# A change to a kernel

A Trainium2 kernel in Tile for eight cores. Each change is traced through the code before it is run; then its result is given, and at the end why.

## The inputs

From the reference program:

~~~python
kernel_name = 'mk_recurrent_d1_jaxref_r8_281d79'
~~~

The reference program's inputs, by name, type and shape, before any split over the cores:

~~~text
L0_attn_x: bfloat16 [16, 256, 128]
L0_attn_Wq: bfloat16 [128, 128]
L0_attn_Aq: bfloat16 [128, 8]
L0_attn_Bq: bfloat16 [8, 128]
L0_attn_Wk: bfloat16 [128, 128]
L0_attn_Ak: bfloat16 [128, 8]
L0_attn_Bk: bfloat16 [8, 128]
L0_attn_Wv: bfloat16 [128, 128]
L0_attn_Av: bfloat16 [128, 8]
L0_attn_Bv: bfloat16 [8, 128]
L0_attn_Wp: bfloat16 [128, 128]
L0_ffn_W1: bfloat16 [8, 128, 512]
L0_ffn_b1: bfloat16 [8, 512]
L0_ffn_W2: bfloat16 [8, 512, 128]
L0_ffn_b2: bfloat16 [8, 128]
L0_ffn_Wr: bfloat16 [128, 8]
L0_ffn_br: bfloat16 [8]
~~~

## The kernel

This version passes the check below.

~~~python
import contextlib
import numpy as np
import ml_dtypes
import concourse.bass as bass
import concourse.tile as tile
from concourse import mybir
from concourse.libnrt import PhysicalAddress, get_dma_mask_from_physical, logical_to_physical_core_id
BF = mybir.dt.bfloat16
F16 = mybir.dt.float16
F32 = mybir.dt.float32
ACTF = mybir.ActivationFunctionType
OP = mybir.AluOpType
AX = mybir.AxisListType
NEG = -1.0e30
MROW = 11
MSC = 64.0
CAP = 128
def input_shard_spec():
    return {"L0_attn_x": (("core_a", "core_b", "hbm"), None, None)}
def _bc(ap, axis, n):
    shape = list(ap.shape)
    shape[axis] = n
    return ap.broadcast_to(shape)
def _consts():
    ident = np.eye(128)
    k = np.arange(32)[:, None]
    c = np.arange(32)[None, :]
    u = np.arange(224)[None, :]
    tri1 = np.where((c > k) | (k == 31), NEG, 0.0)
    win1 = np.where(k == 31, u < 96, (u - 96 == k)).astype(np.float64)
    tri2 = np.where((k > c) | (k == 0), NEG, 0.0)
    win2 = np.where(k == 0, u >= 128, (u - 96 == k)).astype(np.float64)
    mc = np.tile(np.concatenate([tri1, tri2, win1, win2], axis=1), (4, 1))
    jt = np.zeros((128, 256))
    for p in range(128):
        if p % 32 in (8, 9, 10):
            jt[p] = np.arange(256)
        if p % 32 == MROW:
            jt[p] = MSC
    start = 2.0 ** (-(2.0 ** (-(4 - 3))))
    slopes = [np.float32(start * start**i) for i in range(16)]
    al = np.zeros((128, 4), np.float32)
    for g in range(4):
        for r in range(4):
            s = np.float32(slopes[4 * g + r])
            for k in range(3):
                part = np.float32(s.astype(ml_dtypes.bfloat16))
                al[32 * r + 8 + k, g] = -part
                s = np.float32(s - part)
    rank = np.tile(8.0 - np.arange(8), (128, 1))
    base = np.tile(float(CAP) * np.arange(8), (128, 1))
    before = np.arange(128)[:, None] < np.arange(128)[None, :]
    p = np.arange(128)[:, None]
    slot = np.concatenate([p + CAP * np.arange(8), CAP * p, CAP * p + CAP, 0 * p + CAP * np.arange(9)], axis=1)
    return (
        np.concatenate([ident, al, rank, base], axis=1).astype(ml_dtypes.bfloat16),
        np.concatenate([jt, mc, before], axis=1).astype(ml_dtypes.bfloat16),
        np.arange(8 * CAP)[None, :].astype(np.float16),
        slot.astype(np.float32),
    )
def kernel(tc, ins, outs):
    nc = tc.nc
    x_d = ins["L0_attn_x"]
    out = outs[0]
    ca_np, cb_np, ci_np, cs_np = _consts()
    ca_d = nc.inline_tensor(ca_np, name="ca")
    cb_d = nc.inline_tensor(cb_np, name="cb")
    ci_d = nc.inline_tensor(ci_np, name="ci")
    cs_d = nc.inline_tensor(cs_np, name="cs")
    with (
        tc.sbuf_pool(name="s", bufs=1) as s,
        tc.sbuf_pool(name="w", bufs=2) as w,
        tc.psum_pool(name="pa", bufs=2) as pa,
        tc.psum_pool(name="pf", bufs=1) as pf,
        tc.psum_pool(name="pg", bufs=1) as pg,
        tc.psum_pool(name="py", bufs=1) as py,
        tc.psum_pool(name="pm", bufs=1) as pm,
    ):
        x = s.tile([128, 2, 2, 128], BF, name="x")
        ca = s.tile([128, 148], BF, name="ca")
        cb = s.tile([128, 896], BF, name="cb")
        ci = s.tile([128, 8 * CAP], F16, name="ci")
        cs = s.tile([128, 19], F32, name="cs")
        la = s.tile([128, 3, 32], BF, name="la")
        lb = s.tile([128, 128], BF, name="lb")
        wqkv = s.tile([128, 3, 128], BF, name="wqkv")
        wp = s.tile([128, 128], BF, name="wp")
        wr = s.tile([128, 8], BF, name="wr")
        br = s.tile([128, 8], BF, name="br")
        b1 = s.tile([128, 512], BF, name="b1")
        cst = s.tile([128, 128], BF, name="cst")
        nots = s.tile([128, 512], F16, name="nots")
        w1 = s.tile([128, 8, 512], BF, name="w1")
        w2 = s.tile([128, 8, 4, 128], BF, name="w2")
        nc.vector.memset(la[:], 0.0)
        with tc.manual_schedule(engines={mybir.EngineType.SP, mybir.EngineType.Activation}):
            nc.sync.dma_start(out=x[:], in_=x_d[:, :, :].rearrange("b (p c) d -> p b c d", c=2))
            tiny = s.tile([128, 4], F32, name="tiny")
            tiny3 = s.tile([128, 4], F32, name="tiny3")
            nc.vector.memset(tiny[:], 1.0)
            nc.scalar.activation(tiny3[:], tiny[:], ACTF.Exp)
            nc.sync.dma_start(out=ca[:], in_=ca_d[:, :])
            for i, n in enumerate("qkv"):
                (nc.scalar, nc.scalar, nc.sync)[i].dma_start(out=la[:, i, 0:8], in_=ins["L0_attn_A" + n][:, :])
                nc.gpsimd.dma_start(out=lb[32 * i : 32 * i + 8, :], in_=ins["L0_attn_B" + n][:, :])
            for i, n in enumerate("qkv"):
                (nc.scalar, nc.sync, nc.sync)[i].dma_start(out=wqkv[:, i], in_=ins["L0_attn_W" + n][:, :])
            nc.sync.dma_start(out=wr[:], in_=ins["L0_ffn_Wr"][:, :])
            nc.sync.dma_start(out=cb[:], in_=cb_d[:, :])
            nc.sync.dma_start(out=br[:], in_=_bc(ins["L0_ffn_br"][:].unsqueeze(0), 0, 128))
            nc.sync.dma_start(out=ci[:], in_=_bc(ci_d[:, :], 0, 128))
            nc.sync.dma_start(out=cs[:], in_=cs_d[:, :])
            nc.sync.dma_start(out=wp[:], in_=ins["L0_attn_Wp"][:, :])
            for h in range(2):
                es = slice(4 * h, 4 * h + 4)
                nc.sync.dma_start(out=w1[:, es], in_=ins["L0_ffn_W1"][es].rearrange("e d h -> d e h"))
                nc.sync.dma_start(out=w2[:, es], in_=ins["L0_ffn_W2"][es].rearrange("e (p c) d -> p e c d", c=4))
        ident = ca[:, 0:128]
        alb = ca[:, 128:132]
        rank = ca[:, 132:140]
        base = ca[:, 140:148]
        before = cb[:, 768:896]
        jt = cb[:, 0:256]
        tri = cb[:, 256:320].rearrange("p (m c) -> p m c", m=2)
        win = cb[:, 320:768].rearrange("p (m u) -> p m u", m=2)
        mhalf = s.tile([128, 4], F32, name="mhalf")
        wz = s.tile([128, 512], BF, name="wz")
        ones = s.tile([128, 128], BF, name="ones")
        every = [s.tile([128, 7, 256], BF, name=f"every{b}") for b in range(2)]
        nc.vector.memset(wz[:], 0.0)
        nc.gpsimd.memset(mhalf[:], -0.5)
        tiny2 = s.tile([128, 4], F32, name="tiny2")
        nc.gpsimd.tensor_tensor(tiny2[:], mhalf[:], mhalf[:], OP.mult)
        psel = s.tile([128, 16, 32], BF, name="psel")
        nc.vector.memset(psel[:], 0.0)
        nc.vector.memset(ones[:], 1.0)
        nc.vector.memset(every[0][:], 0.0)
        nc.vector.memset(every[1][:, 3:7], 0.0)
        nc.gpsimd.tensor_copy(psel[:, :, 0:8], ident.rearrange("p (h d) -> p h d", d=8))
        psel = psel[:].rearrange("p h d -> p (h d)")
        nm = [s.tile([128, 128], BF, name=f"nm{i}") for i in range(2)]
        v1 = s.tile([128, 4, 16, 9], F16, name="v1")
        pz = py.tile([128, 512], F32, name="pz", tag="y")
        def pre(n):
            for _ in range(n):
                nc.tensor.matmul(pz[:], wz[:, 0:128], wz[:], start=True, stop=True)
        pre(6)
        al = s.tile([128, 4], F32, name="al")
        st = s.tile([128, 4, 6], F32, name="st")
        mv = s.tile([128, 4, 2], F32, name="mv")
        ve = s.tile([128, 4], F32, name="ve")
        rstd = s.tile([128, 4], F32, name="rstd")
        xn = s.tile([128, 4, 128], F16, name="xn")
        xc = x[:].rearrange("p b c d -> p (b c) d")
        aT = s.tile([96, 128], BF, name="aT")
        xT = s.tile([128, 4, 128], BF, name="xT")
        we = s.tile([128, 3, 128], F16, name="we")
        wqT = s.tile([128, 512], F16, name="wqT")
        wkT = s.tile([128, 512], F16, name="wkT")
        wvT = s.tile([128, 128], F16, name="wvT")
        xnT = s.tile([128, 2, 256], F16, name="xnT")
        xnT2 = xnT[:].rearrange("d b t -> d (b t)")
        wpT = s.tile([128, 128], BF, name="wpT")
        mcs = s.tile([128, 4, 8], F32, name="mcs")
        lgc = s.tile([128, 4, 8], F32, name="lgc")
        lmx = s.tile([128, 4], F32, name="lmx")
        eqm = s.tile([128, 4, 8], F32, name="eqm")
        idx = s.tile([128, 4], BF, name="idx")
        oh = s.tile([128, 4, 8], BF, name="oh")
        pc = s.tile([128, 4, 8], F32, name="pc")
        sid = s.tile([128, 4], F32, name="sid")
        sidh = s.tile([128, 4], F16, name="sidh")
        sidb = s.tile([128, 512], F16, name="sidb")
        flag = s.tile([128, 1], mybir.dt.int32, name="flag")
        qT = [s.tile([128, 2, 256], F16, name=f"qT{g}") for g in range(4)]
        kT = [s.tile([128, 2, 256], F16, name=f"kT{g}") for g in range(4)]
        with tc.manual_schedule(
            engines={mybir.EngineType.PE, mybir.EngineType.DVE, mybir.EngineType.Activation, mybir.EngineType.Pool}
        ):
            for c in range(4):
                nc.vector.bn_stats(st[:, c], xc[:, c])
            for c in range(4):
                nc.vector.bn_aggr(mv[:, c], st[:, c])
            nc.vector.tensor_scalar(ve[:], mv[:, :, 1], 1e-5, None, OP.add)
            nc.gpsimd.tensor_tensor(rstd[:], ve[:], mhalf[:], OP.pow)
            nc.vector.tensor_copy(al[:], alb)
            paT = pf.tile([96, 128], BF, name="paT", tag="f")
            nc.tensor.transpose(paT[:], la[:].rearrange("p n r -> p (n r)"), ident)
            nc.scalar.activation(aT[:], paT[:], ACTF.Copy, scale=2.0)
            pt = pg.tile([128, 4, 128], BF, name="pt", tag="g")
            for c in range(4):
                nc.tensor.transpose(pt[:, c], xc[:, c], ident)
            nc.scalar.copy(xT[:], pt[:])
            pab = pa.tile([128, 2, 512], F32, name="pab", tag="a")
            pav = pm.tile([128, 128], F32, name="pav", tag="m")
            for i in range(3):
                dst = pab[:, i, 0:128] if i < 2 else pav[:]
                nc.tensor.matmul(dst, aT[32 * i : 32 * i + 8, :], lb[32 * i : 32 * i + 8, :], start=True, stop=True)
            pre(2)
            nc.vector.tensor_tensor(we[:, 0:2], pab[:, :, 0:128], wqkv[:, 0:2], OP.add)
            pwq = pf.tile([128, 512], F32, name="pwq", tag="f")
            nc.tensor.matmul(pwq[:], we[:, 0], psel, start=True, stop=True)
            pwk = pg.tile([128, 512], F32, name="pwk", tag="g")
            nc.tensor.matmul(pwk[:], we[:, 1], psel, start=True, stop=True)
            prl = pa.tile([128, 2, 512], F32, name="prl", tag="a")
            rl = prl[:, 0, 0:40].rearrange("p (n e) -> p n e", e=8)
            for c in range(4):
                nc.tensor.matmul(rl[:, c], xT[:, c], wr[:], start=True, stop=True)
            nc.tensor.matmul(rl[:, 4], ones[:], wr[:], start=True, stop=True)
            nc.vector.tensor_tensor(mcs[:], _bc(mv[:, :, 0:1], 2, 8), _bc(rl[:, 4:5], 1, 4), OP.mult)
            for c in range(4):
                nc.vector.tensor_scalar(xn[:, c], xc[:, c], mv[:, c, 0:1], rstd[:, c : c + 1], OP.subtract, OP.mult)
            nc.vector.tensor_tensor(lgc[:], rl[:, 0:4], mcs[:], OP.subtract)
            nc.vector.tensor_tensor(we[:, 2], pav[:], wqkv[:, 2], OP.add)
            ptn0 = py.tile([128, 2, 128], F32, name="ptn0", tag="y")
            ptn1 = pm.tile([128, 2, 128], F32, name="ptn1", tag="m")
            for c in range(2):
                nc.tensor.matmul(ptn0[:, c], xn[:, c], ident, start=True, stop=True)
            nc.tensor.matmul(ptn1[:, 1], xn[:, 3], ident, start=True, stop=True)
            nc.tensor.matmul(ptn1[:, 0], xn[:, 2], ident, start=True, stop=True)
            nc.scalar.activation(wqT[:], pwq[:], ACTF.Copy, scale=1.0 / np.sqrt(8.0))
            nc.scalar.copy(wkT[:], pwk[:])
            nc.scalar.copy(xnT[:, 0].rearrange("d (p c) -> d p c", c=2), ptn0[:].rearrange("d c p -> d p c"))
            nc.vector.tensor_copy(xnT[:, 1].rearrange("d (p c) -> d p c", c=2), ptn1[:].rearrange("d c p -> d p c"))
            nc.vector.tensor_tensor(lgc[:], lgc[:], _bc(rstd[:].unsqueeze(2), 2, 8), OP.mult)
            nc.vector.tensor_tensor(lgc[:], lgc[:], _bc(br[:].unsqueeze(1), 1, 4), OP.add)
            nc.vector.tensor_reduce(lmx[:], lgc[:], axis=AX.X, op=OP.max)
            nc.gpsimd.memset(v1[:], 1.0)
            nc.gpsimd.memset(every[1][:, 0:3], 0.0)
            for i in range(2):
                nc.gpsimd.memset(nm[i][:], 0.0)
            nc.gpsimd.memset(b1[:], 0.0)
            nc.gpsimd.memset(cst[:], 0.0)
            nc.gpsimd.memset(nots[:], 1.0)
            def qk(g, bq, bk):
                pq = bq[0].tile([128, 512], F32, name="pq", tag=bq[1])
                pk = bk[0].tile([128, 512], F32, name="pk", tag=bk[1])
                nc.tensor.matmul(pq[:], wqT[:, g * 128 : g * 128 + 128], xnT2, start=True, stop=True)
                nc.tensor.matmul(pk[:], wkT[:, g * 128 : g * 128 + 128], xnT2, start=True, stop=g == 0)
                if g > 0:
                    nc.tensor.matmul(pk[:], ident, _bc(jt.unsqueeze(1), 1, 2), start=False, stop=True)
                nc.scalar.activation(
                    qT[g][:].rearrange("p b t -> p (b t)"), pq[:], ACTF.Identity, bias=al[:, g : g + 1]
                )
                return pk
            def kadd(g, pk):
                pkv = pk[:].rearrange("p (b t) -> p b t", b=2)
                if g == 0:
                    nc.vector.tensor_tensor(kT[g][:], pkv, _bc(jt.unsqueeze(1), 1, 2), OP.add)
                elif g < 3:
                    nc.scalar.copy(kT[g][:], pkv)
                else:
                    nc.vector.tensor_copy(kT[g][:], pkv)
            rankb = _bc(rank.unsqueeze(1), 1, 4)
            kadd(0, qk(0, (pf, "f"), (pg, "g")))
            nc.vector.tensor_tensor(eqm[:], lgc[:], _bc(lmx[:].unsqueeze(2), 2, 8), OP.is_equal)
            nc.vector.tensor_tensor(eqm[:], eqm[:], rankb, OP.mult)
            nc.vector.tensor_reduce(idx[:], eqm[:], axis=AX.X, op=OP.max)
            nc.vector.tensor_tensor(oh[:], rankb, _bc(idx[:].unsqueeze(2), 2, 8), OP.is_equal)
            pk1 = qk(1, (py, "y"), (pm, "m"))
            pwv = pa.tile([128, 2, 512], F32, name="pwv", tag="a")
            nc.tensor.matmul(pwv[:, 0, 0:128], we[:, 2], ident, start=True, stop=True)
            pwp = pwv[:, 1, 64:128].bitcast(BF)
            nc.tensor.transpose(pwp, wp[:], ident)
            nc.scalar.copy(wvT[:], pwv[:, 0, 0:128])
            nc.scalar.activation(wpT[:], pwp, ACTF.Copy, scale=0.5)
            kadd(1, pk1)
        nc.sync.dma_start(out=b1[0:8], in_=ins["L0_ffn_b1"][:, :])
        nc.sync.dma_start(out=cst[32:40], in_=ins["L0_ffn_b2"][:, :])
        sel = s.tile([128, 4, 8 * CAP], F16, name="sel")
        selT = s.tile([128, 8, 512], F16, name="selT")
        xg = s.tile([128, 8 * CAP], F16, name="xg")
        Y = s.tile([128, 8, 128], BF, name="Y")
        yacc = {}
        b1v = b1[:].rearrange("e (p c) -> e p c", c=4)
        def positions():
            pp = pf.tile([128, 5, 8], F32, name="pp", tag="f")
            nc.tensor.matmul(pp[:, 0:4], before, oh[:], start=True, stop=False, skip_group_check=True)
            for k in range(1, 5):
                nc.tensor.matmul(pp[:, k:5], ones[:], oh[:, 0 : 5 - k], start=False, stop=k == 4, skip_group_check=True)
            return pp
        def slots(pp):
            nc.vector.scalar_tensor_tensor(
                pc[:], pp[:, 0:4], CAP - 1.0, _bc(base.unsqueeze(1), 1, 4), OP.min, OP.add
            )
            nc.vector.tensor_reduce(flag[:], pp[:, 4], axis=AX.X, op=OP.max)
            nc.vector.tensor_tensor(pc[:], pc[:], oh[:], OP.mult)
        def slot_ids():
            nc.vector.tensor_reduce(sid[:], pc[:], axis=AX.X, op=OP.add)
            nc.vector.tensor_copy(sidh[:], sid[:])
        def bcast_slots():
            ps = pf.tile([128, 2, 2, 128], F32, name="psid", tag="f")
            for c in range(4):
                nc.tensor.matmul(
                    ps[:, c // 2, c % 2], _bc(sidh[:, c : c + 1], 1, 128), ident, start=True, stop=True
                )
            nc.scalar.copy(sidb[:].rearrange("d (b p c) -> d b c p", b=2, c=2), ps[:])
        def vproj():
            ps = pg.tile([128, 4, 128], F32, name="pv", tag="g")
            for c in range(4):
                nc.tensor.matmul(ps[:, c], xnT2[:, c * 128 : c * 128 + 128], wvT[:], start=True, stop=True)
            nc.scalar.copy(v1[:, :, :, 0:8], ps[:].rearrange("p c (h d) -> p c h d", d=8))
        def select(c):
            nc.vector.tensor_scalar(sel[:, c], ci[:], sid[:, c : c + 1], None, OP.is_equal)
        def selectT(eng, e):
            eng.tensor_scalar(selT[:, e], sidb[:], cs[:, e : e + 1], None, OP.is_equal)
        def absent():
            lt = w.tile([8, 512], F16, name="lt", bufs=1)
            nc.gpsimd.tensor_scalar(lt[:], sidb[0:8], cs[0:8, 8:9], None, OP.is_lt)
            nc.gpsimd.tensor_scalar(nots[0:8], sidb[0:8], cs[0:8, 9:10], None, OP.is_ge)
            nc.gpsimd.tensor_tensor(nots[0:8], nots[0:8], lt[:], OP.add)
        def gather(h):
            ps = (pf, pg)[h].tile([128, 512], F32, name="pxg", tag="fg"[h])
            cols = slice(512 * h, 512 * h + 512)
            for c in range(4):
                nc.tensor.matmul(ps[:], xn[:, c], sel[:, c, cols], start=c == 0, stop=c == 3)
            if h == 0:
                nc.scalar.copy(xg[:, cols], ps[:])
            else:
                nc.vector.tensor_copy(xg[:, cols], ps[:])
        hs = {}
        def up(e, act):
            ps = pf.tile([128, 4, 128], F32, name="ph", tag="f")
            w1v = w1[:, e].rearrange("d (p c) -> d p c", c=4)
            for c in range(4):
                nc.tensor.matmul(ps[:, c], w1v[:, :, c], xg[:, CAP * e : CAP * e + CAP], start=True, stop=False)
                nc.tensor.matmul(ps[:, c], b1v[:, :, c], _bc(ident[:, e : e + 1], 1, CAP), start=False, stop=True)
            h = w.tile([128, 4, 128], BF, name="h", bufs=3)
            if act:
                nc.scalar.activation(h[:], ps[:], ACTF.Relu)
            else:
                nc.vector.tensor_scalar(h[:], ps[:], 0.0, None, OP.max)
            hs[e] = h
        def down(e):
            q, i = divmod(e, 4)
            if i == 0:
                yacc["g"] = pg.tile([128, 4, 128], F32, name="pY", tag="g")
            ps = yacc["g"]
            for c in range(4):
                nc.tensor.matmul(ps[:, i], hs[e][:, c], w2[:, e, c], start=c == 0, stop=c == 3)
            if i == 3:
                nc.vector.tensor_copy(Y[:, 4 * q : 4 * q + 4], ps[:])
                nc.sync.dma_start(out=cst[4 * q : 4 * q + 4], in_=Y[CAP - 1 : CAP, 4 * q : 4 * q + 4])
        def unsort(e):
            if e == 0:
                yacc["y"] = py.tile([128, 512], F32, name="yT", tag="y")
            nc.tensor.matmul(yacc["y"][:], Y[:, e], selT[:, e], start=e == 0, stop=False)
        def consts():
            nc.tensor.matmul(yacc["y"][:], cst[:], nots[:], start=False, stop=True)
        def dense():
            yT = yacc["y"]
            nc.tensor.matmul(yT[:], wz[:, 0:128], wz[:], start=True, stop=False)
            with tc.For_i(0, 8) as e:
                ge = w.tile([128, 512], F16, name="ge", bufs=1)
                xm = w.tile([128, 512], F16, name="xm", bufs=1)
                lo, hi = cs[:, bass.ds(e + 10, 1)], cs[:, bass.ds(e + 11, 1)]
                nc.vector.tensor_scalar(ge[:], sidb[:], lo, None, OP.is_ge)
                nc.vector.scalar_tensor_tensor(ge[:], sidb[:], hi, ge[:], OP.is_lt, OP.mult)
                nc.vector.tensor_tensor(xm[:], ge[:], xnT2, OP.mult)
                w1v = w1[:, bass.ds(e, 1)].rearrange("d o (p c) -> d (o p) c", c=4)
                for c in range(4):
                    ps = pf.tile([128, 512], F32, name="phd", tag="f")
                    nc.tensor.matmul(ps[:], w1v[:, :, c], xm[:], start=True, stop=False)
                    nc.tensor.matmul(ps[:], b1v[:, :, c], _bc(ident[:, bass.ds(e, 1)], 1, 512), start=False, stop=True)
                    h = w.tile([128, 512], BF, name="hd", bufs=2)
                    nc.scalar.activation(h[:], ps[:], ACTF.Relu)
                    w2v = w2[:, bass.ds(e, 1), c].rearrange("d o p -> d (o p)")
                    nc.tensor.matmul(yT[:], w2v, h[:], start=False, stop=False, skip_group_check=True)
            nc.tensor.matmul(yT[:], cst[32:40], _bc(ones[32:40, 0:1], 1, 512), start=False, stop=True)
        mx = [s.tile([128, 4, 4, 3], F32, name=f"mx{b}") for b in range(2)]
        def rows(n):
            b, g, rr = n // 8, (n // 2) % 4, n % 2
            return b, g, rr
        def masks(S, k, r, m):
            rg = slice(32 * r, 32 * r + 32)
            for blk in range(4):
                dg = S[:, k].rearrange("p (n c) -> p n c", c=128)[:, 0:4:2, 32 * blk : 32 * blk + 32]
                yield dg, win[rg, m, 96 - 32 * blk : 224 - 32 * blk], _bc(tri[rg, m : m + 1], 1, 2)
        def s1(n):
            b, g, rr = rows(n)
            S = pa.tile([128, 2, 512], F32, name="S", tag="a")
            ops = []
            for k in range(2):
                r = 2 * rr + k
                q = qT[g][32 * r : 32 * r + MROW, b]
                kk = kT[g][32 * r : 32 * r + MROW, b]
                ops.append([
                    (S[:, k, 128:384], q[:, 128:256], kk[:, 0:256]),
                    (S[:, k, 0:128], q[:, 0:128], kk[:, 0:128]),
                    *masks(S, k, r, 0),
                ])
            return S, ops
        def emit(lists):
            for t, step in enumerate(zip(*lists)):
                for dst, lh, rh in step:
                    nc.tensor.matmul(dst, lh, rh, start=t == 0, stop=t == len(lists[0]) - 1, skip_group_check=True)
        def rowmax(n, S):
            b, g, rr = rows(n)
            nc.vector.tensor_reduce(
                mx[b][:, g, 2 * rr : 2 * rr + 2, :],
                S[:, :, 0:384].rearrange("p k (n c) -> p k n c", c=128),
                axis=AX.X,
                op=OP.max,
            )
        def fold(n):
            b, g, rr = rows(n)
            m = mx[b][:, g, 2 * rr : 2 * rr + 2]
            t = nm[n % 2]
            nc.vector.tensor_copy(t[:, 0:2], m[:, :, 0])
            nc.vector.tensor_tensor(t[:, 2:4], m[:, :, 1], m[:, :, 2], OP.max)
        mts = {}
        NDMA = 14
        sel4 = s.tile([128, 4], F16, name="sel4")
        nc.gpsimd.tensor_scalar(sel4[:], ident[:, 0:4], MSC, None, OP.mult)
        def fold_b(n):
            b, g, rr = rows(n)
            if "m" not in yacc:
                yacc["m"] = pm.tile([128, 512], F32, name="mall", tag="m")
            ps = yacc["m"][:, 384:448].bitcast(BF)
            nc.tensor.transpose(ps, nm[n % 2][:], ident)
            mt = w.tile([128, 128], F16, name="mT", bufs=4)
            nc.scalar.activation(mt[:], ps, ACTF.Copy, scale=-1.0 / MSC)
            if n < NDMA:
                p0 = 64 * rr + MROW
                for q in range(2):
                    nc.sync.dma_start(
                        out=qT[g][p0 : p0 + 33 : 32, b, 128 * q : 128 * q + 128], in_=mt[2 * q : 2 * q + 2, :]
                    )
            else:
                mts[n] = mt
        o = s.tile([128, 2, 2, 128], BF, name="o")
        oT = s.tile([128, 2, 256], BF, name="oT")
        pend = {}
        po = {}
        def s2(n):
            b, g, rr = rows(n)
            S = pa.tile([128, 2, 512], F32, name="S", tag="a")
            hi = MROW + 1 if n < NDMA else MROW
            ops = []
            for k in range(2):
                r = 2 * rr + k
                q = qT[g][32 * r : 32 * r + hi, b]
                kk = kT[g][32 * r : 32 * r + hi, b]
                ops.append([
                    (S[:, k, 0:256], kk[:, 0:128], q[:, 0:256]),
                    (S[:, k, 256:384], kk[:, 128:256], q[:, 128:256]),
                    *masks(S, k, r, 1),
                ])
            return S, ops
        def submax(n, S):
            if n >= NDMA:
                for k in range(2):
                    for blk in range(3):
                        c = k if blk == 0 else 2 + k
                        nc.tensor.matmul(
                            S[:, k, 128 * blk : 128 * blk + 128],
                            _bc(sel4[:, c : c + 1], 1, 128),
                            mts[n][:],
                            start=False,
                            stop=False,
                            skip_group_check=True,
                        )
        def probs(n, S):
            P = w.tile([128, 2, 384], F16, name="P", bufs=3)
            nc.scalar.activation(P[:], S[:, :, 0:384], ACTF.Exp)
            pend[n] = P
        def pv(n):
            b, g, rr = rows(n)
            P = pend.pop(n)
            if n % 8 == 0:
                po[b] = yacc["m"][:, 0:288].rearrange("p (q h d) -> p q h d", q=2, h=16)
            p = po[b]
            for k in range(2):
                hh = 4 * g + 2 * rr + k
                nc.tensor.matmul(p[:, 0, hh], P[:, k, 0:128], v1[:, 2 * b, hh], start=True, stop=True, skip_group_check=True)
                nc.tensor.matmul(p[:, 1, hh], P[:, k, 128:256], v1[:, 2 * b, hh], start=True, stop=False, skip_group_check=True)
                nc.tensor.matmul(p[:, 1, hh], P[:, k, 256:384], v1[:, 2 * b + 1, hh], start=False, stop=True, skip_group_check=True)
        def norm(b, h0, h1):
            p = po[b][:, :, h0:h1]
            rc = w.tile([128, 2, 16], F32, name="rc")
            r = rc[:, :, 0 : h1 - h0]
            nc.vector.reciprocal(r, p[:, :, :, 8])
            nc.vector.tensor_tensor(
                o[:, b].rearrange("p q (h d) -> p q h d", d=8)[:, :, h0:h1],
                p[:, :, :, 0:8],
                _bc(r.unsqueeze(3), 3, 8),
                OP.mult,
            )
        def norm_b(b):
            pt = (pf, pg)[b].tile([128, 2, 128], BF, name="poT", tag="fg"[b])
            for qb in range(2):
                nc.tensor.transpose(pt[:, qb], o[:, b, qb], ident)
            nc.vector.tensor_copy(oT[:, b], pt[:].rearrange("d q t -> d (q t)"))
        th = s.tile([128, 512], F32, name="th")
        gT = s.tile([128, 2, 256], BF, name="gT")
        gt = s.tile([128, 2, 2, 128], BF, name="gt")
        def gate():
            yT = yacc["y"]
            nc.scalar.activation(th[:], yT[:], ACTF.Tanh, scale=0.5)
            nc.vector.scalar_tensor_tensor(gT[:].rearrange("d b t -> d (b t)"), th[:], 1.0, yT[:], OP.add, OP.mult)
        def gate_b():
            pt = pg.tile([128, 2, 2, 128], BF, name="pgt", tag="g")
            for b in range(2):
                gv = gT[:, b].rearrange("d (p c) -> d p c", c=2)
                for c in range(2):
                    nc.tensor.transpose(pt[:, b, c], gv[:, :, c], ident)
            nc.vector.tensor_copy(gt[:], pt[:])
        res = s.tile([128, 2, 2, 128], BF, name="res")
        def final(b):
            ps = pf.tile([128, 2, 128], F32, name="pao", tag="f")
            ov = oT[:, b].rearrange("d (p c) -> d p c", c=2)
            for c in range(2):
                nc.tensor.matmul(ps[:, c], ov[:, :, c], wpT[:], start=True, stop=True)
            t = w.tile([128, 2, 128], BF, name="t")
            nc.vector.tensor_tensor(t[:], ps[:], gt[:, b], OP.mult)
            nc.vector.tensor_tensor(res[:, b], t[:], x[:, b], OP.add)
        def send(cc, b):
            for arm in tc.SwitchCoreId([mybir.EngineType.Pool], n=256):
                base = arm.logical - arm.logical % 8
                rank_ = arm.logical % 8
                phys0 = logical_to_physical_core_id(base, arm.node_id_4) % 128
                if rank_ == 0:
                    inc = 0
                    for r in range(1, 8):
                        ph = logical_to_physical_core_id(base + r, arm.node_id_4) % 128
                        inc += bin(get_dma_mask_from_physical(ph, phys0)).count("1")
                    if b == 0:
                        cc.wait_entry_barrier(synchronizes=[e[:] for e in every])
                    cc.wait_inc(cc.sems[b], inc, acquire=[every[b][:]])
                else:
                    me = int(arm) % 128
                    pa0 = PhysicalAddress.from_phys(phys0)
                    cc.remote_dma(
                        every[b][:, rank_ - 1],
                        res[:, b].rearrange("p c d -> p (c d)"),
                        remote_sem=cc.sems[b],
                        pid=pa0.pnc,
                        routing_id=pa0.rid,
                        dma_engine_mask=get_dma_mask_from_physical(me, phys0),
                    )
        SK = 3
        N = 16
        def warm(n, pool=None):
            tag = "y" if pool is None else "f" if pool is pf else "g"
            pz = (pool or py).tile([128, 512], F32, name="pzw", tag=tag)
            for _ in range(n):
                nc.tensor.matmul(pz[:], wz[:, 0:128], wz[:], start=True, stop=True)
        UNSORT = {10: (0,), 11: (1,), 12: (2, 3), 13: (4, 5), 14: (6, 7)}
        ENG = {mybir.EngineType.PE, mybir.EngineType.DVE, mybir.EngineType.Activation, mybir.EngineType.Pool}
        with tc.collective(replica_groups=[list(range(8))], shared_outs=[e[:] for e in every], sems=2) as cc:
            with contextlib.ExitStack() as part:
                part.enter_context(tc.manual_schedule(engines=ENG))
                for i in range(N):
                    j = i - SK
                    if i == 1:
                        Sa = S_1
                    else:
                        Sa, ops = s1(i)
                        Sb = None
                        if j >= 0:
                            Sb, ops2 = s2(j)
                            ops = ops + ops2
                        emit(ops)
                    if i == 0:
                        S_1, ops = s1(1)
                        emit(ops)
                        pp = positions()
                        warm(3)
                    if i == 2:
                        warm(2)
                    if i == N - 1:
                        probs(j, Sb)
                    if i >= 1:
                        fold_b(i - 1)
                    if i == 1:
                        warm(2)
                    if i == N - 1:
                        warm(3, pf)
                    rowmax(i, Sa)
                    if i == 0:
                        slots(pp)
                    if i == 1:
                        slot_ids()
                        select(0)
                    if i == 2:
                        select(2)
                    fold(i)
                    if 0 <= j < N - 1 - SK:
                        probs(j, Sb)
                    if i == 1:
                        select(1)
                        vproj()
                    if i == 2:
                        select(3)
                        bcast_slots()
                        kadd(2, qk(2, (py, "y"), (pg, "g")))
                        for e in range(8):
                            selectT(nc.gpsimd, e)
                        absent()
                    if i == 3:
                        gather(0)
                        kadd(3, qk(3, (py, "y"), (pg, "g")))
                    if i == 4:
                        gather(1)
                    if i == 8:
                        over = nc.values_load(flag[0:1, 0:1])
                    if 4 <= i < 12:
                        up(i - 4, True)
                    for e in UNSORT.get(i, ()):
                        unsort(e)
                    if 12 < i < N - 1:
                        warm(1, pf)
                    if j - 1 >= 0:
                        pv(j - 1)
                        if j - 1 == 7:
                            norm(0, 0, 16)
                        if j - 1 == 8:
                            norm_b(0)
                    if 5 <= i < 13:
                        down(i - 5)
                    if i == 14:
                        consts()
                        part.close()
                        with tc.If(over >= CAP):
                            dense()
                        part.enter_context(tc.manual_schedule(engines=ENG))
                    if i == 15:
                        gate()
                S14, ops = s2(14)
                emit(ops)
                fold_b(15)
                submax(14, S14)
                probs(14, S14)
                pv(12)
                norm(1, 0, 10)
                warm(1, pf)
                S13, ops = s2(13)
                emit(ops)
                probs(13, S13)
                gate_b()
                S15, ops = s2(15)
                emit(ops)
                submax(15, S15)
                probs(15, S15)
                pv(14)
                final(0)
                pv(13)
                warm(1, pg)
                pv(15)
                norm(1, 10, 16)
                norm_b(1)
                final(1)
            for b in range(2):
                send(cc, b)
        orow = out[:, :, :].rearrange("b (p c) d -> p b (c d)", c=2)
        nc.sync.dma_start(out=orow[:, 0:1], in_=res[:, 0:1].rearrange("p b c d -> p b (c d)"))
        nc.sync.dma_start(out=orow[:, 2:16:2], in_=every[0][:])
        nc.scalar.dma_start(out=orow[:, 1:2], in_=res[:, 1:2].rearrange("p b c d -> p b (c d)"))
        nc.scalar.dma_start(out=orow[:, 3:9:2], in_=every[1][:, 0:3])
        nc.sync.dma_start(out=orow[:, 9:16:2], in_=every[1][:, 3:7])
~~~

## The check

Each version is built for the chip and then run in the instruction-level simulator with its race detector on. The run must end, and the outputs must be finite and agree with the reference within bounds. A version can fail by a data race, a semaphore race, a deadlock, NaN or inf, wrong values, a read of memory that it has not written, or a refusal by the build. The simulator fills memory that was never written with NaN and refuses most reads of bytes that still belong to an earlier tile. Tile gives a tile its slot at its first write; tiles of one tag take their slots in the order in which the code first writes them, while other ready work may be reordered; a deadlock over slots is found when the kernel is built.

## Change 1, to the kernel above

~~~diff
--- before.py
+++ after.py
@@ -99,12 +99,17 @@
             tiny3 = s.tile([128, 4], F32, name="tiny3")
             nc.vector.memset(tiny[:], 1.0)
             nc.scalar.activation(tiny3[:], tiny[:], ACTF.Exp)
-            nc.sync.dma_start(out=ca[:], in_=ca_d[:, :])
+            A = [ins["L0_attn_A" + n] for n in "qkv"]
+            W = [ins["L0_attn_W" + n] for n in "qkv"]
+            nc.sync.dma_start(out=la[:, 0, 0:8], in_=A[0][:, :])
+            nc.scalar.dma_start(out=la[:, 2, 0:8], in_=A[2][:, :])
+            nc.sync.dma_start(out=la[:, 1, 0:8], in_=A[1][:, :])
+            nc.scalar.dma_start(out=ca[:], in_=ca_d[:, :])
+            nc.sync.dma_start(out=wqkv[:, 0], in_=W[0][:, :])
+            nc.sync.dma_start(out=wqkv[:, 1], in_=W[1][:, :])
+            nc.scalar.dma_start(out=wqkv[:, 2], in_=W[2][:, :])
             for i, n in enumerate("qkv"):
-                (nc.scalar, nc.scalar, nc.sync)[i].dma_start(out=la[:, i, 0:8], in_=ins["L0_attn_A" + n][:, :])
                 nc.gpsimd.dma_start(out=lb[32 * i : 32 * i + 8, :], in_=ins["L0_attn_B" + n][:, :])
-            for i, n in enumerate("qkv"):
-                (nc.scalar, nc.sync, nc.sync)[i].dma_start(out=wqkv[:, i], in_=ins["L0_attn_W" + n][:, :])
             nc.sync.dma_start(out=wr[:], in_=ins["L0_ffn_Wr"][:, :])
             nc.sync.dma_start(out=cb[:], in_=cb_d[:, :])
             nc.sync.dma_start(out=br[:], in_=_bc(ins["L0_ffn_br"][:].unsqueeze(0), 0, 128))
@@ -196,7 +201,7 @@
             for i in range(3):
                 dst = pab[:, i, 0:128] if i < 2 else pav[:]
                 nc.tensor.matmul(dst, aT[32 * i : 32 * i + 8, :], lb[32 * i : 32 * i + 8, :], start=True, stop=True)
-            pre(2)
+            pre(1)
             nc.vector.tensor_tensor(we[:, 0:2], pab[:, :, 0:128], wqkv[:, 0:2], OP.add)
             pwq = pf.tile([128, 512], F32, name="pwq", tag="f")
             nc.tensor.matmul(pwq[:], we[:, 0], psel, start=True, stop=True)
@@ -211,7 +216,6 @@
             for c in range(4):
                 nc.vector.tensor_scalar(xn[:, c], xc[:, c], mv[:, c, 0:1], rstd[:, c : c + 1], OP.subtract, OP.mult)
             nc.vector.tensor_tensor(lgc[:], rl[:, 0:4], mcs[:], OP.subtract)
-            nc.vector.tensor_tensor(we[:, 2], pav[:], wqkv[:, 2], OP.add)
             ptn0 = py.tile([128, 2, 128], F32, name="ptn0", tag="y")
             ptn1 = pm.tile([128, 2, 128], F32, name="ptn1", tag="m")
             for c in range(2):
@@ -251,6 +255,7 @@
                     nc.scalar.copy(kT[g][:], pkv)
                 else:
                     nc.vector.tensor_copy(kT[g][:], pkv)
+            nc.vector.tensor_tensor(we[:, 2], pav[:], wqkv[:, 2], OP.add)
             rankb = _bc(rank.unsqueeze(1), 1, 4)
             kadd(0, qk(0, (pf, "f"), (pg, "g")))
             nc.vector.tensor_tensor(eqm[:], lgc[:], _bc(lmx[:].unsqueeze(2), 2, 8), OP.is_equal)
~~~

### Trace

1. The diff, hunk by hunk.
 - Hunk 1a: the load of `ca` moves from the SP queue to the Activation queue, after the load of `la[:, 2, 0:8]`. Buffer `ca`, [128, 148] BF.
 - Hunk 1b: the three `la[:, i, 0:8]` loads change queue and order: i=0 on SP, i=2 on Activation, i=1 on SP.
 - Hunk 1c: the three `wqkv[:, i]` loads go to SP, SP, Activation instead of Activation, SP, SP.
 - Hunk 1d: the `lb` loads stay on GpSimd, alone in their loop. New Python names `A` and `W` hold input handles.
 - Hunk 2: `pre(2)` becomes `pre(1)`, one filler matmul fewer into `pz` (pool `py`, tag "y").
 - Hunks 3 and 4: `nc.vector.tensor_tensor(we[:, 2], pav[:], wqkv[:, 2], OP.add)` leaves its place before `ptn0`/`ptn1` and goes after the definition of `kadd`, before `rankb`. It touches `we[:, 2]` (SBUF), `pav` (pool `pm`, tag "m") and `wqkv[:, 2]`.

2. Hunks 1a to 1c. Is any byte lost or loaded from the wrong tensor? `A[0]`, `A[1]`, `A[2]` are `L0_attn_Aq`, `Ak`, `Av`, written to `la` indices 0, 1, 2. `W[0..2]` go to `wqkv` indices 0, 1, 2. Each of the seven destinations is written once, as before. All are plain bf16 loads from SP or Activation, where the Trainium skill's DMA page places plain transfers. The names `A` and `W` are not used elsewhere; `w`, `w1` and `wp` are different names. This closes.

3. Does the zeroing of `la` still precede the loads? `nc.vector.memset(la[:], 0.0)` stands before the block, and each load of `la[:, i, 0:8]` overlaps it as a write after a write, which Tile tracks and gives a semaphore wait. The transpose of `la` reads all three slices and depends on all three loads. No order between the SP and Activation queues is needed, because the destinations are disjoint. Closed.

4. Does `ca` on the Activation queue create a cycle? Ahead of it on Activation stand the `tiny3` Exp, which needs only the memset of `tiny`, and the `la[:, 2]` load, which needs only the memset of `la`. Neither needs `ca`. The readers of `ca` (`psel` copy, `al` copy, transposes) come later. On Activation the first compute that needs `ca` is the `aT` activation, issued after the load. Closed.

5. Hunk 1d: the three `lb` loads on GpSimd fill partitions 0-7, 32-39 and 64-71. The matmuls read exactly `lb[32 * i : 32 * i + 8, :]`. Unchanged and closed.

6. Hunk 2: `pre(1)` writes zeros times zeros into `pz`, with `start=True, stop=True`. No later code reads `pz`. The next tile of tag "y" is `ptn0`, whose first write waits for the `pz` matmuls on PE, the same queue and earlier. One matmul fewer changes timing only. Closed.

7. Hunks 3 and 4, facts about slots. `pm` is `tc.psum_pool(name="pm", bufs=1)`, so tag "m" has one slot. The tiles of tag "m" in code order are `pav`, then `ptn1`, then the `pk` of `qk(1, (py, "y"), (pm, "m"))`, then `mall`. PSUM has 8 banks: `pa` uses 2 slots of 2 banks (4), and `pf`, `pg`, `py`, `pm` use one each, so all 8 are taken. No second bank could serve `ptn1` while `pav` lives.

8. Facts about accesses. `pav` is written by PE at i = 2 of the loop with `dst = ... else pav[:]`. Its only reader is the moved add. `ptn1` is first written by PE at `nc.tensor.matmul(ptn1[:, 1], xn[:, 3], ident, ...)`, and read by DVE at `nc.vector.tensor_copy(xnT[:, 1].rearrange(...), ptn1[:]...)`.

9. DVE order inside the block. The block is `tc.manual_schedule(engines={PE, DVE, Activation, Pool})`, and both the add and the copy are inside it, so DVE takes the written order. Before the change it is: `mcs`, four `xn` tensor_scalars, `lgc` subtract, the `we[:, 2]` add, the `xnT[:, 1]` copy. The add reads `pav`, frees the slot, PE fills `ptn1`, and the copy follows.
 After the change it is: `mcs`, four `xn`, `lgc` subtract, the `xnT[:, 1]` copy, `lgc` mult, `lgc` add, `lmx` reduce, and only then the `we[:, 2]` add. The definitions of `qk` and `kadd` in between emit nothing.

10. Suspicion: can `ptn1` get its slot? A tile's release depends on all its accessors, so the release of `pav` needs the `we[:, 2]` add. The first write of `ptn1` needs that release. The `xnT[:, 1]` copy needs the `ptn1` matmuls. The `we[:, 2]` add stands behind that copy on DVE, whose queue the Trainium skill's PSUM page calls strict FIFO. The chain is: `ptn1` matmul → release of `pav` → `we[:, 2]` add → `xnT[:, 1]` copy → `ptn1` matmul. That is a closed cycle on one slot.

11. Can anything break the cycle? Could DVE run the add before the copy? The list of engines names DVE, so the written order holds. Could `ptn1` be written later on PE? The copy still needs it, and it stands in front of the add. Could `ptn1` take other memory? `bufs=1` and the tag "m" say no. Could the slot be reused before the add reads `pav`? The slot belongs to `pav` until its last accessor, and the add is a recorded accessor written after `ptn1`'s write. The cycle stands on every schedule.

12. Remaining places, briefly. `we[:, 2]` is next read by `nc.tensor.matmul(pwv[:, 0, 0:128], we[:, 2], ident, ...)`, still later in code than the moved add, so the data dependency would be in order. The add has one PSUM input and one SBUF input, legal for VectorE, and its fp16 output is in SBUF. `wqkv[:, 2]` is loaded long before. The add stands before `qk(1, ...)`, so the third tile of tag "m" adds no cycle of its own.

13. Weighing. The loads and the filler change close. The moved add forms a wait cycle between DVE order and the single slot of tag "m", certain on every schedule and met while the kernel is built, before any value is computed. The forecast is a deadlock over the slot shared by `pav` and `ptn1`.

Verdict before the run: it deadlocks (chance of passing: 3 in 100).

### Result

The version deadlocked.

~~~text
concourse.bass_interp.DeadlockException: Deadlock detected!
Tile ptn1_264 (needed by I-267, InstMatmult from kernel.py::223) is waiting for a slot of tag 'm' of pool 'pm' (bufs=1); all of that tag's slots are held by pav_241.
If the tiles on a line above must be live at the same time, raise bufs= for their tag or give some of them another tag.
Core 0, ins I-268, InstMatmult from kernel.py::224 deadlocked waiting for instruction I-267, InstMatmult from kernel.py::223 to start in instruction I-268
Core 0, ins I-272, InstTensorCopy from kernel.py::228 deadlocked waiting for instruction I-267, InstMatmult from kernel.py::223 to complete in instruction I-272
Core 0, ins I-272, InstTensorCopy from kernel.py::228 deadlocked waiting for instruction I-268, InstMatmult from kernel.py::224 to complete in instruction I-272
Core 0, ins I-273, InstTensorTensor from kernel.py::229 deadlocked waiting for instruction I-272, InstTensorCopy from kernel.py::228 to start in instruction I-273
Core 0, ins I-274, InstTensorTensor from kernel.py::230 deadlocked waiting for instruction I-273, InstTensorTensor from kernel.py::229 to complete in instruction I-274
Core 0, ins I-275, InstTensorReduce from kernel.py::231 deadlocked waiting for instruction I-274, InstTensorTensor from kernel.py::230 to complete in instruction I-275
Core 0, ins I-283, InstTensorTensor from kernel.py::258 deadlocked waiting for instruction I-275, InstTensorReduce from kernel.py::231 to start in instruction I-283
Core 0, ins I-286, InstMatmult from kernel.py::242 deadlocked waiting for instruction I-272, InstTensorCopy from kernel.py::228 to complete in instruction I-286
Core 0, ins I-286, InstMatmult from kernel.py::242 deadlocked waiting for instruction I-268, InstMatmult from kernel.py::224 to start in instruction I-286
Core 0, ins I-287, InstMatmult from kernel.py::243 deadlocked waiting for instruction I-272, 
~~~

## Trying a fix

Steps 9 to 11 of the trace already found this fault. The message confirms it: ptn1_264 (I-267) waits for the only slot of tag 'm', held by pav_241; the copy I-272 waits for I-267, and the moved add I-283 waits behind it on DVE. The repair puts that add before the copy again.

~~~diff
--- before.py
+++ after.py
@@ -217,4 +217,5 @@
                 nc.vector.tensor_scalar(xn[:, c], xc[:, c], mv[:, c, 0:1], rstd[:, c : c + 1], OP.subtract, OP.mult)
             nc.vector.tensor_tensor(lgc[:], rl[:, 0:4], mcs[:], OP.subtract)
+            nc.vector.tensor_tensor(we[:, 2], pav[:], wqkv[:, 2], OP.add)
             ptn0 = py.tile([128, 2, 128], F32, name="ptn0", tag="y")
             ptn1 = pm.tile([128, 2, 128], F32, name="ptn1", tag="m")
@@ -256,5 +257,4 @@
                 else:
                     nc.vector.tensor_copy(kT[g][:], pkv)
-            nc.vector.tensor_tensor(we[:, 2], pav[:], wqkv[:, 2], OP.add)
             rankb = _bc(rank.unsqueeze(1), 1, 4)
             kadd(0, qk(0, (pf, "f"), (pg, "g")))
~~~

With the add ahead of the `xnT[:, 1]` copy, DVE reads `pav` without needing `ptn1`, so the slot of tag "m" is released and the PE matmuls into `ptn1` can start. The reordered loads and `pre(1)` stay. No tile or byte is added. The remaining risk is a fault of the new load order that the deadlock hid; the destinations are disjoint and each load precedes its readers, so it is small. Chance of passing: 95 in 100.

The patched version passed the check.

The run confirms that the add ahead of the `xnT[:, 1]` copy cures the deadlock, in the simulator alone, as the patched version was not run on a chip. The patch adds no order beyond the kernel before the change. It gives up the later place of the `we[:, 2]` add and keeps the load order and `pre(1)`, which no run tested apart from each other. Any place on DVE ahead of that copy would free the slot too, provided that it is written after the matmul into `pav`.

## Why change 1 failed

The deciding rule is that a tile keeps its slot until its last accessor, against a fixed engine order. That the moved add is the last accessor of `pav` comes from the code; the message shows `pav` holding the slot. Before the change, the written DVE order protected these lines: the only reader of `pav` stood ahead of the first DVE instruction that needs `ptn1`.

The build stops while the instructions are being ordered, so no program exists and nothing reaches a chip.

The trace in hindsight. Steps 9 and 10 decided it, and both hold. The message confirms each link except the one from the add to the release of `pav`, which comes from the code. Step 11's point that DVE cannot run the add earlier is borne out too. The questions of steps 2 to 6 about the moved loads and the shorter `pre(1)` are settled together, for the simulator, by the patched version, which keeps both.

To carry over. When a read of a PSUM tile is moved later on a manually scheduled engine, check that it still stands before that engine's first instruction that needs, directly or through other engines, the tile that is to take its slot. With `bufs=1` that is the next tile of the same tag.
